# A change to a kernel

A Trainium2 kernel in raw Bass. Each change is traced through the code before it is run; then its result is given, and at the end why.

## The reference

~~~python
import numpy as np
import jax
import jax.numpy as jnp
def _softmax(x, axis=-1):
    return jax.nn.softmax(x, axis=axis)
def _gelu(x):
    return jax.nn.gelu(x, approximate=True)
def _silu(x):
    return jax.nn.silu(x)
def _sigmoid(x):
    return jax.nn.sigmoid(x)
def _layernorm(x, axis=-1, eps=1e-5):
    m = jnp.mean(x, axis=axis, keepdims=True)
    v = jnp.var(x, axis=axis, keepdims=True)
    return (x - m) / jnp.sqrt(v + eps)
def _scatter_add(tgt, idx, src, axis=0):
    return tgt.at[idx].add(src)
def _segment_sum(src, seg, n):
    return jax.ops.segment_sum(src, seg, n)
kernel_name = 'mk_adj_resnorm_d1_adj_512_8852c8'
def setup_inputs(seed: int = 0):
    np.random.seed(seed)
    _w = jnp.asarray
    def _rec_inputs():
        import jax
        import jax.numpy as jnp
        _gk = jax.random.key(seed)
        x = -0.000929 + 1 * jax.random.normal(jax.random.fold_in(_gk, 1), (8, 2048, 512), jnp.float32)
        _a = jax.random.bernoulli(jax.random.fold_in(_gk, 2), 0.0078125, (2048, 2048))
        adj = _a.astype(jnp.int32)
        return x, adj
    x, adj = _rec_inputs()
    def _L0_gnn_setup():
        import jax, jax.numpy as jnp
        import numpy as np
        B, K, DIN, DOUT = (32, 64, 512, 512)
        key = jax.random.key(seed)
        k1, k2, k3, k4 = jax.random.split(key, 4)
        x = jax.random.normal(k1, (B, K, DIN), dtype=jnp.float32)
        adj = jax.random.randint(k2, (K, K), 0, 2, dtype=jnp.int32)
        W = jax.random.normal(k3, (DOUT, 2 * DIN), dtype=jnp.float32) * 0.02
        b = jax.random.normal(k4, (DOUT,), dtype=jnp.float32) * 0.02
        return {'x': x, 'adj': adj, 'W': W, 'b': b}
    _L0_gnn_all = _L0_gnn_setup()
    _L0_gnn_in = {k: v for k, v in _L0_gnn_all.items() if k in ('W', 'b', )}
    del _L0_gnn_all
    return {
        "x": x,
        "adj": adj,
        "L0_gnn_W": _L0_gnn_in["W"],
        "L0_gnn_b": _L0_gnn_in["b"],
    }
def reference(x, adj, L0_gnn_W, L0_gnn_b):
    import jax
    import jax.numpy as jnp
    def _L0_gnn_ref(x, adj, W, b):
        import jax, jax.numpy as jnp
        import numpy as np
        B, K, DIN, DOUT = (32, 64, 512, 512)
        Din = x.shape[-1]
        Wi, Wj = (W[:, :Din], W[:, Din:])
        mi = jnp.einsum('bkd,od->bko', x, Wi)
        mj = jnp.einsum('bkd,od->bko', x, Wj)
        a = adj.astype(x.dtype)
        deg = a.sum(axis=1)
        out = deg[None, :, None] * (mi + b) + jnp.einsum('ij,bjo->bio', a, mj)
        return out
    x = _layernorm(x + _L0_gnn_ref(x, adj, L0_gnn_W, L0_gnn_b), axis=-1)
    return x
_drawn_inputs = setup_inputs
def setup_inputs(seed=0):
    import zlib
    import numpy as np
    out = dict(_drawn_inputs(seed))
    spreads = {}
    factors = {}
    for name, (base, spread) in spreads.items():
        noise = np.random.default_rng([zlib.crc32(name.encode()), seed]).standard_normal(out[name].shape)
        drawn = base * np.exp(spread * noise) if base else spread * noise
        out[name] = jnp.asarray(drawn.astype(out[name].dtype))
    for name, factor in factors.items():
        out[name] = (out[name] * factor).astype(out[name].dtype)
    return out
~~~

## The kernel

This version passes the check below.

~~~python
import concourse.bass as bass
from concourse import mybir
from contextlib import ExitStack
def bass_adj_resnorm(nc, x, xt, adjt, wt, b, out):
    fp32 = mybir.dt.float32
    fp32r = mybir.dt.float32r
    bf16 = mybir.dt.bfloat16
    i32 = mybir.dt.int32
    u32 = mybir.dt.uint32
    i8 = mybir.dt.int8
    ALU = mybir.AluOpType
    ACT = mybir.ActivationFunctionType
    AX = mybir.AxisListType
    NB, N, D = x.shape
    DO = wt.shape[2]
    P = 128
    NT = N // P
    DK = D // P
    IB = N // DO
    TPB = DO // P
    GT = 4
    AB = 4
    NG = NT // GT
    NP = NT // 2
    TILES = NB * NT
    WARM_UP = 48
    LN = 7
    EPS = 1e-5
    HI_BITS = 0xFFFFF000
    S = 4096.0
    x_tiles = x.rearrange("b (t p) d -> (b t) p d", p=P)
    out_tiles = out.rearrange("b (t p) d -> (b t) p d", p=P)
    ctx = ExitStack()
    with ctx:
        def sb(name, shape, dt):
            return ctx.enter_context(nc.sbuf_tensor(name, shape, dt))
        def pb(name):
            return ctx.enter_context(nc.psum_tensor(name, [P, 512], fp32))
        def sem(name):
            return ctx.enter_context(nc.semaphore(name))
        mi_dram = nc.dram_tensor("mi_dram", [TILES, P, DO], fp32, kind="Internal").ap()
        adjT8 = sb("adjT8", [P, NT, N], i8)
        adjT = [sb(f"adjT{s}", [P, NT, P], fp32r) for s in range(2)]
        mj_hi = sb("mj_hi", [P, NT, DO], fp32r)
        mj_lo = sb("mj_lo", [P, NT, DO], fp32r)
        W_hi = sb("W_hi", [P, 2 * DK, DO], fp32r)
        W_lo = sb("W_lo", [P, 2 * DK, DO], fp32r)
        W_df = sb("W_df", [P, 2 * DK, DO], fp32r)
        x_raw = [sb(f"x_raw{s}", [P, D], fp32) for s in range(2)]
        x_top = sb("x_top", [P, D], fp32)
        x_hi = [sb(f"x_hi{s}", [P, D], fp32r) for s in range(2)]
        x_lo = [sb(f"x_lo{s}", [P, D], fp32r) for s in range(2)]
        x_df = [sb(f"x_df{s}", [P, D], fp32r) for s in range(2)]
        cross = [sb(f"cross{h}", [P, DO], fp32) for h in range(2)]
        mj = sb("mj", [P, DO], fp32)
        mi = sb("mi", [P, DO], fp32)
        mi_in = [sb(f"mi_in{s}", [P, DO], fp32) for s in range(2)]
        r = [sb(f"r{s}", [P, D], fp32) for s in range(GT)]
        adj_in = [sb(f"adj_in{s}", [P, DO], i32) for s in range(AB)]
        deg_part = sb("deg_part", [P, DO], fp32)
        bias = sb("bias", [P, DO], fp32)
        deg = sb("deg", [P, NT], fp32)
        ones = sb("ones", [P, 2], fp32)
        warm = sb("warm", [P, P], bf16)
        stats = sb("stats", [P, 6], fp32)
        mean_var = sb("mean_var", [P, 2], fp32)
        var_eps = sb("var_eps", [P, 1], fp32)
        std = sb("std", [P, 1], fp32)
        inv0 = sb("inv0", [P, 1], fp32)
        newton = sb("newton", [P, 2], fp32)
        inv_std = sb("inv_std", [P, 1], fp32)
        main_ps = [pb(f"main_ps{h}") for h in range(2)]
        cross_ps = [pb(f"cross_ps{h}") for h in range(2)]
        agg_ps = [pb(f"agg_ps{s}") for s in range(2)]
        deg_ps = pb("deg_ps")
        w_stage = [r[0], r[1], r[2], r[3], mi_in[0], mi_in[1], deg_part, mi]
        w_top = [mj, cross[1]]
        w_loaded = [sem(f"w_loaded{c}") for c in range(2 * DK)]
        w_top_ready = sem("w_top_ready")
        w_hi_ready = sem("w_hi_ready")
        w_lo_ready = sem("w_lo_ready")
        w_ready = sem("w_ready")
        b_loaded = sem("b_loaded")
        x_loaded = [sem(f"x_loaded{s}") for s in range(2)]
        x_top_ready = sem("x_top_ready")
        x_rest_ready = sem("x_rest_ready")
        x_parts_ready = sem("x_parts_ready")
        x_df_ready = sem("x_df_ready")
        cross_done = sem("cross_done")
        cross_ready = sem("cross_ready")
        main_done = sem("main_done")
        mj_ready = sem("mj_ready")
        mj_hi_ready = sem("mj_hi_ready")
        mj_lo_ready = sem("mj_lo_ready")
        mi_ready = sem("mi_ready")
        mi_stored = sem("mi_stored")
        mi_loaded = [sem(f"mi_loaded{s}") for s in range(2)]
        r_loaded = [sem(f"r_loaded{s}") for s in range(GT)]
        adj_loaded = [sem(f"adj_loaded{s}") for s in range(AB)]
        adj_cast = sem("adj_cast")
        deg_part_ready = sem("deg_part_ready")
        deg_in_psum = sem("deg_in_psum")
        deg_ready = sem("deg_ready")
        adjT_ready = sem("adjT_ready")
        zeroed = sem("zeroed")
        mib_ready = sem("mib_ready")
        res_ready = sem("res_ready")
        agg_done = sem("agg_done")
        sum_ready = sem("sum_ready")
        ln_step = sem("ln_step")
        std_ready = sem("std_ready")
        norm_ready = sem("norm_ready")
        out_stored = [sem(f"out_stored{s}") for s in range(GT)]
        block = ctx.enter_context(nc.Block())
        CHUNKS = IB * NT
        PROJ_CHUNKS = 2
        AGG_CHUNKS = [0, 3, 3, 3, 3, 2, 2, 4, 4, 4, 4, 0, 0, 0, 0, 0]
        def agg_chunks(i):
            first = PROJ_CHUNKS * NT + sum(AGG_CHUNKS[:i])
            return range(first, first + AGG_CHUNKS[i])
        def over_batches(eng, batch):
            batch(0)
            with eng.Fori(1, NB - 1) as bt:
                batch(bt)
            batch(NB - 1)
        def over_groups(eng, zero, final, group):
            if zero:
                for g in range(NG):
                    group(g)
            elif final:
                with eng.Fori(0, NG - 1) as g:
                    group(g)
                group(NG - 1)
            else:
                with eng.Fori(0, NG) as g:
                    group(g)
        def known(*v):
            return all(isinstance(a, int) for a in v)
        @block.sync
        def _(sp):
            def load_chunk(c):
                if c >= AB:
                    sp.wait_ge(adj_cast, c - AB + 1)
                    sp.wait_ge(deg_part_ready, c - AB + 1)
                sp.dma_start(adj_in[c % AB][:, :], adjt[c // NT, c % NT]).then_inc(adj_loaded[c % AB], 16)
            sp.dma_start(x_raw[0][:, :], xt[0]).then_inc(x_loaded[0], 16)
            for c in range(DK, 2 * DK):
                sp.dma_start(w_stage[c][:, :], wt[c]).then_inc(w_loaded[c], 16)
            sp.dma_start(x_raw[1][:, :], xt[1]).then_inc(x_loaded[1], 16)
            for c in range(DK):
                sp.dma_start(w_stage[c][:, :], wt[c]).then_inc(w_loaded[c], 16)
            sp.dma_start(bias[:, :], b.partition_broadcast(P)).then_inc(b_loaded, 16)
            for c in range(AB):
                load_chunk(c)
            def load_mi(m, u):
                sp.dma_start(mi_in[u % 2][:, :], mi_dram[m]).then_inc(mi_loaded[u % 2], 16)
            def load_r(m, u):
                sp.dma_start(r[u][:, :], x_tiles[m]).then_inc(r_loaded[u], 16)
            def batch(bt):
                zero = known(bt) and bt == 0
                base = NT * bt
                def proj(g):
                    for u in range(GT):
                        n = base + GT * g + u
                        if zero:
                            for c in range(PROJ_CHUNKS * (GT * g + u), PROJ_CHUNKS * (GT * g + u + 1)):
                                load_chunk(c + AB)
                        sp.wait_ge(mi_ready, n + 1)
                        sp.dma_start(mi_dram[n], mi[:, :]).then_inc(mi_stored, 16)
                over_groups(sp, zero, False, proj)
                sp.wait_ge(mi_stored, 16 * (base + 2))
                for u in range(2):
                    load_mi(base + u, u)
                for u in range(GT - 1):
                    if not zero:
                        sp.wait_ge(out_stored[u], 16 * NG * bt)
                    load_r(base + u, u)
                def agg(g):
                    for u in range(GT):
                        i = GT * g + u
                        m = base + i
                        begin = known(g) and g == 0
                        ending = known(g) and g == NG - 1
                        if begin and u == 0:
                            sp.wait_ge(mi_stored, 16 * (base + NT))
                        if not (ending and u >= GT - 2):
                            sp.wait_ge(res_ready, m + 1)
                            load_mi(m + 2, u)
                        if not (ending and u >= 1):
                            if not (zero and begin and u == 0):
                                sp.wait_ge(out_stored[(u + 3) % GT], 16 * (NG * bt + g + (u + 3) // GT))
                            load_r(m + 3, (u + 3) % GT)
                        if zero:
                            for c in agg_chunks(i):
                                if c + AB < CHUNKS:
                                    load_chunk(c + AB)
                        sp.wait_ge(norm_ready, m + 1)
                        sp.dma_start(out_tiles[m], r[u][:, :]).then_inc(out_stored[u], 16)
                agg(0)
                if zero:
                    for g in range(1, NG - 1):
                        agg(g)
                else:
                    with sp.Fori(1, NG - 1) as g:
                        agg(g)
                agg(NG - 1)
            over_batches(sp, batch)
            for u in range(GT):
                sp.wait_ge(out_stored[u], 16 * NG * NB)
        @block.gpsimd
        def _(pool):
            pool.memset(warm[:, :], 0.0).then_inc(zeroed, 1)
            pool.memset(ones[:, :], 1.0).then_inc(zeroed, 1)
            def difference(n, s):
                pool.wait_ge(x_parts_ready, 2 * n + 2)
                pool.tensor_tensor(x_df[s][:, :], x_top[:, :], x_lo[s][:, :].bitcast(fp32),
                                   ALU.subtract).then_inc(x_df_ready, 1)
            def rest_of_mj(n, t):
                pool.wait_ge(mj_hi_ready, n + 1)
                pool.tensor_tensor(mj_lo[:, bass.ds(t, 1), :].rearrange("p t d -> p (t d)"), mj[:, :],
                                   mj_hi[:, bass.ds(t, 1), :].rearrange("p t d -> p (t d)").bitcast(fp32),
                                   ALU.subtract).then_inc(mj_lo_ready, 1)
            def add_bias(m, u, turn):
                pool.wait_ge(mi_loaded[u % 2], turn)
                pool.tensor_tensor(mi_in[u % 2][:, :], mi_in[u % 2][:, :], bias[:, :], ALU.add).then_inc(mib_ready, 1)
            difference(0, 0)
            def batch(bt):
                zero = known(bt) and bt == 0
                final = known(bt) and bt == NB - 1
                def proj(g):
                    for u in range(GT):
                        n = NT * bt + GT * g + u
                        if not (final and known(g) and g == NG - 1 and u == GT - 1):
                            difference(n + 1, (u + 1) % 2)
                        rest_of_mj(n, GT * g + u)
                over_groups(pool, zero, final, proj)
                if zero:
                    pool.wait_ge(b_loaded, 16)
                with pool.Fori(0, NP) as k:
                    for u in range(2):
                        add_bias(NT * bt + 2 * k + u, u, 16 * (NP * bt + k + 1))
            over_batches(pool, batch)
        @block.tensor
        def _(pe):
            def project(n, s, h, first):
                half = 1 - h
                if first and h == 0:
                    pe.wait_ge(w_ready, DK)
                if first and h == 1:
                    pe.wait_ge(w_ready, 2 * DK)
                if h == 0:
                    pe.wait_ge(x_df_ready, n + 1)
                if not first:
                    pe.wait_ge(cross_ready, 2 * n - 1 + h)
                for k in range(DK):
                    last = nc.tensor.matmul(cross_ps[h][:, :], x_df[s][:, k * P:(k + 1) * P],
                                            W_df[:, half * DK + k, :], start=(k == 0), stop=(k == DK - 1))
                last.then_inc(cross_done, 1)
                if first and h == 0:
                    pe.wait_ge(w_hi_ready, DK)
                if first and h == 1:
                    pe.wait_ge(w_hi_ready, 2 * DK)
                if not first:
                    pe.wait_ge(mj_ready if h == 0 else mi_ready, n)
                for k in range(DK):
                    nc.tensor.matmul(main_ps[h][:, :], x_hi[s][:, k * P:(k + 1) * P],
                                     W_hi[:, half * DK + k, :], start=(k == 0), stop=False)
                    last = nc.tensor.matmul(main_ps[h][:, :], x_lo[s][:, k * P:(k + 1) * P],
                                            W_lo[:, half * DK + k, :], start=False, stop=(k == DK - 1))
                last.then_inc(main_done, 1)
            def degrees(q):
                pe.wait_ge(deg_part_ready, NT * (q + 1))
                for t in range(TPB):
                    last = nc.tensor.matmul(deg_ps[:, 2 * t:2 * t + 2], deg_part[:, t * P:(t + 1) * P], ones[:, :],
                                            start=True, stop=True)
                last.then_inc(deg_in_psum, 1)
            def aggregate(bt, i, s, first, wait_free):
                m = NT * bt + i
                if wait_free:
                    pe.wait_ge(sum_ready, m - 1)
                pe.wait_ge(adjT_ready, m + 1)
                if first:
                    pe.wait_ge(mj_lo_ready, NT * bt + NT - 1)
                for j in range(NT):
                    if first and j == NT - 1:
                        pe.wait_ge(mj_lo_ready, NT * bt + NT)
                    for part in (mj_hi, mj_lo):
                        last = nc.tensor.matmul(agg_ps[s][:, :], adjT[s][:, j, :], part[:, j, :],
                                                start=(j == 0 and part is mj_hi),
                                                stop=(j == NT - 1 and part is mj_lo))
                last.then_inc(agg_done, 1)
            def batch(bt):
                zero = known(bt) and bt == 0
                final = known(bt) and bt == NB - 1
                def proj(g):
                    for u in range(GT):
                        n = NT * bt + GT * g + u
                        for h in range(2):
                            project(n, u % 2, h, zero and known(g) and g == 0 and u == 0)
                            if zero and g == 2 and u == 0 and h == 0:
                                degrees(0)
                over_groups(pe, zero, False, proj)
                if zero:
                    for i in range(NT):
                        if i == 1:
                            degrees(1)
                        if i == 7:
                            degrees(2)
                        if i == 11:
                            degrees(3)
                        aggregate(0, i, i % 2, i == 0, i >= 2)
                else:
                    for i in range(2):
                        aggregate(bt, i, i, i == 0, True)
                    with pe.Fori(1, NP) as k:
                        for i in range(2):
                            aggregate(bt, 2 * k + i, i, False, True)
            pe.wait_ge(zeroed, 2)
            with pe.Fori(0, WARM_UP // 4) as _:
                for _ in range(4):
                    nc.tensor.matmul(agg_ps[0][:, 0:P], warm[:, :], warm[:, :], start=True, stop=True)
            over_batches(pe, batch)
        @block.scalar
        def _(act):
            def copy_w_hi(c, order):
                act.wait_ge(w_top_ready, order + 1)
                nc.scalar.activation(W_hi[:, c, :], w_top[order % 2][:, :], ACT.Copy).then_inc(w_hi_ready, 1)
            def parts(n, s):
                act.wait_ge(x_top_ready, n + 1)
                if not (known(n) and n < 2):
                    act.wait_ge(main_done, 2 * n - 2)
                nc.scalar.activation(x_hi[s][:, :], x_top[:, :], ACT.Copy).then_inc(x_parts_ready, 1)
                act.wait_ge(x_rest_ready, n + 1)
                nc.scalar.activation(x_lo[s][:, :], x_raw[s][:, :], ACT.Copy, scale=S).then_inc(x_parts_ready, 1)
            def load_x(n, s):
                act.wait_ge(x_parts_ready, 2 * n - 2)
                act.dma_start(x_raw[s][:, :], xt[n]).then_inc(x_loaded[s], 16)
            def take_cross(n, h):
                act.wait_ge(cross_done, 2 * n + 1 + h)
                if not (known(n) and n == 0):
                    act.wait_ge(mj_ready if h == 0 else mi_ready, n)
                elif h == 1:
                    act.wait_ge(w_ready, 2 * DK)
                    act.wait_ge(w_hi_ready, 2 * DK)
                nc.scalar.activation(cross[h][:, :], cross_ps[h][:, :], ACT.Copy).then_inc(cross_ready, 1)
            def top_of_mj(n, t):
                act.wait_ge(mj_ready, n + 1)
                nc.scalar.activation(mj_hi[:, bass.ds(t, 1), :].rearrange("p t d -> p (t d)"), mj[:, :],
                                     ACT.Copy).then_inc(mj_hi_ready, 1)
            def cast_chunk(c):
                s = c % AB
                act.wait_ge(adj_loaded[s], 16 * (c // AB + 1))
                q, j = c // NT, c % NT
                nc.scalar.activation(adjT8[:, j, q * DO:(q + 1) * DO], adj_in[s][:, :], ACT.Copy).then_inc(adj_cast, 1)
            def widen(i, s, chunks):
                if chunks is not None:
                    act.wait_ge(adj_cast, chunks)
                nc.scalar.activation(adjT[s][:, :, :], adjT8[:, :, bass.ds(i * P, P)], ACT.Copy).then_inc(adjT_ready, 1)
            def root(m):
                act.wait_ge(ln_step, LN * m + 3)
                nc.scalar.activation(std[:, :], var_eps[:, :], ACT.Sqrt).then_inc(std_ready, 1)
            for order in range(DK):
                copy_w_hi(DK + order, order)
            parts(0, 0)
            load_x(2, 0)
            for order in range(DK):
                copy_w_hi(order, DK + order)
            def batch(bt):
                zero = known(bt) and bt == 0
                final = known(bt) and bt == NB - 1
                def proj(g):
                    last_group = known(g) and g == NG - 1
                    for u in range(GT):
                        t = GT * g + u
                        n = NT * bt + t
                        if not (final and last_group and u == GT - 1):
                            parts(n + 1, (u + 1) % 2)
                        take_cross(n, 0)
                        if not (final and last_group and u >= GT - 3):
                            load_x(n + 3, (u + 1) % 2)
                        if zero:
                            cast_chunk(PROJ_CHUNKS * t)
                        take_cross(n, 1)
                        top_of_mj(n, t)
                        if zero:
                            cast_chunk(PROJ_CHUNKS * t + 1)
                        if last_group and u in (0, 2):
                            widen(u // 2, u // 2, NT if zero else None)
                over_groups(act, zero, True, proj)
                if zero:
                    for i in range(NT):
                        for c in agg_chunks(i):
                            cast_chunk(c)
                        if i < NT - 2:
                            act.wait_ge(agg_done, i + 1)
                            widen(i + 2, i % 2, NT * ((i + 2) // TPB + 1))
                        root(i)
                else:
                    with act.Fori(0, NP - 1) as k:
                        for i in range(2):
                            m = NT * bt + 2 * k + i
                            act.wait_ge(agg_done, m + 1)
                            widen(2 * k + i + 2, i, None)
                            root(m)
                    for i in range(2):
                        root(NT * bt + NT - 2 + i)
            over_batches(act, batch)
        @block.vector
        def _(dve):
            def split_w(c, order):
                top = w_top[order % 2]
                dve.wait_ge(w_loaded[c], 16)
                if order >= 2:
                    dve.wait_ge(w_hi_ready, order - 1)
                    dve.wait_ge(w_ready, order - 1)
                nc.vector.tensor_scalar(top[:, :].bitcast(u32), w_stage[c][:, :].bitcast(u32),
                                        HI_BITS, None, ALU.bitwise_and).then_inc(w_top_ready, 1)
                dve.wait_ge(w_top_ready, order + 1)
                nc.vector.tensor_tensor(W_lo[:, c, :], w_stage[c][:, :], top[:, :], ALU.subtract).then_inc(w_lo_ready, 1)
                dve.wait_ge(w_lo_ready, order + 1)
                nc.vector.scalar_tensor_tensor(W_df[:, c, :], top[:, :], 1.0 / S, W_lo[:, c, :].bitcast(fp32),
                                               ALU.mult, ALU.subtract).then_inc(w_ready, 1)
            def split_x(n, s, turn):
                dve.wait_ge(x_loaded[s], turn)
                if not (known(n) and n == 0):
                    dve.wait_ge(x_parts_ready, 2 * n)
                    dve.wait_ge(x_df_ready, n)
                nc.vector.tensor_scalar(x_top[:, :].bitcast(u32), x_raw[s][:, :].bitcast(u32),
                                        HI_BITS, None, ALU.bitwise_and).then_inc(x_top_ready, 1)
                dve.wait_ge(x_top_ready, n + 1)
                nc.vector.tensor_tensor(x_raw[s][:, :], x_raw[s][:, :], x_top[:, :],
                                        ALU.subtract).then_inc(x_rest_ready, 1)
            def combine_mj(n):
                dve.wait_ge(main_done, 2 * n + 1)
                dve.wait_ge(cross_ready, 2 * n + 1)
                if not (known(n) and n == 0):
                    dve.wait_ge(mj_lo_ready, n)
                else:
                    dve.wait_ge(w_hi_ready, 2 * DK)
                nc.vector.scalar_tensor_tensor(mj[:, :], main_ps[0][:, :], 1.0 + 1.0 / S, cross[0][:, :],
                                               ALU.mult, ALU.subtract).then_inc(mj_ready, 1)
            def combine_mi(n):
                dve.wait_ge(main_done, 2 * n + 2)
                dve.wait_ge(cross_ready, 2 * n + 2)
                if not (known(n) and n == 0):
                    dve.wait_ge(mi_stored, 16 * n)
                nc.vector.scalar_tensor_tensor(mi[:, :], main_ps[1][:, :], 1.0 + 1.0 / S, cross[1][:, :],
                                               ALU.mult, ALU.subtract).then_inc(mi_ready, 1)
            def count_chunk(c):
                s = c % AB
                dve.wait_ge(adj_loaded[s], 16 * (c // AB + 1))
                if c == 0:
                    dve.wait_ge(w_ready, 2 * DK)
                if c % NT == 0:
                    if c:
                        dve.wait_ge(deg_in_psum, c // NT)
                    nc.vector.tensor_copy(deg_part[:, :], adj_in[s][:, :]).then_inc(deg_part_ready, 1)
                else:
                    dve.wait_ge(deg_part_ready, c)
                    nc.vector.tensor_tensor(deg_part[:, :], deg_part[:, :], adj_in[s][:, :],
                                            ALU.add).then_inc(deg_part_ready, 1)
            def take_degrees(q):
                dve.wait_ge(deg_in_psum, q + 1)
                nc.vector.tensor_copy(deg[:, q * TPB:(q + 1) * TPB],
                                      deg_ps[:, 0:2 * TPB].rearrange("p (t c) -> p t c", c=2)[:, :, 0]
                                      ).then_inc(deg_ready, 1)
            def residual(m, i, u, turn):
                dve.wait_ge(mib_ready, m + 1)
                dve.wait_ge(r_loaded[u], turn)
                if known(m) and m < NT:
                    dve.wait_ge(deg_ready, m // TPB + 1)
                nc.vector.scalar_tensor_tensor(r[u][:, :], mi_in[u % 2][:, :], deg[:, bass.ds(i, 1)], r[u][:, :],
                                               ALU.mult, ALU.add).then_inc(res_ready, 1)
            def normalise(m, u, s):
                dve.wait_ge(res_ready, m + 1)
                dve.wait_ge(agg_done, m + 1)
                nc.vector.tensor_tensor(r[u][:, :], agg_ps[s][:, :], r[u][:, :], ALU.add).then_inc(sum_ready, 1)
                dve.drain()
                nc.vector.bn_stats(stats[:, :], r[u][:, :]).then_inc(ln_step, 1)
                dve.drain()
                nc.vector.bn_aggr(mean_var[:, :], stats[:, :]).then_inc(ln_step, 1)
                dve.wait_ge(ln_step, LN * m + 2)
                nc.vector.tensor_scalar_add(var_eps[:, :], mean_var[:, 1:2], EPS).then_inc(ln_step, 1)
                dve.wait_ge(std_ready, m + 1)
                nc.vector.reciprocal(inv0[:, :], std[:, :]).then_inc(ln_step, 1)
                dve.wait_ge(ln_step, LN * m + 4)
                nc.vector.scalar_tensor_tensor(newton[:, 0:1], inv0[:, :], var_eps[:, :], inv0[:, :],
                                               ALU.mult, ALU.mult).then_inc(ln_step, 1)
                dve.wait_ge(ln_step, LN * m + 5)
                nc.vector.tensor_scalar(newton[:, 1:2], newton[:, 0:1], -0.5, 1.5,
                                        ALU.mult, ALU.add).then_inc(ln_step, 1)
                dve.wait_ge(ln_step, LN * m + 6)
                nc.vector.tensor_tensor(inv_std[:, :], inv0[:, :], newton[:, 1:2], ALU.mult).then_inc(ln_step, 1)
                dve.wait_ge(ln_step, LN * m + 7)
                nc.vector.tensor_scalar(r[u][:, :], r[u][:, :], mean_var[:, 0:1], inv_std[:, :],
                                        ALU.subtract, ALU.mult).then_inc(norm_ready, 1)
            split_w(DK, 0)
            split_x(0, 0, 16)
            for order in range(1, DK):
                split_w(DK + order, order)
            for order in range(DK):
                split_w(order, DK + order)
            split_x(1, 1, 16)
            def batch(bt):
                zero = known(bt) and bt == 0
                final = known(bt) and bt == NB - 1
                def proj(g):
                    for u in range(GT):
                        t = GT * g + u
                        n = NT * bt + t
                        combine_mj(n)
                        if not (final and known(g) and g == NG - 1 and u >= GT - 2):
                            split_x(n + 2, u % 2, 16 * (NP * bt + 2 * g + u // 2 + 2))
                        if zero:
                            count_chunk(PROJ_CHUNKS * t)
                        combine_mi(n)
                        if zero:
                            count_chunk(PROJ_CHUNKS * t + 1)
                        if zero and g == 3 and u == 1:
                            take_degrees(0)
                over_groups(dve, zero, final, proj)
                base = NT * bt
                residual(base, 0, 0, 16 * (NG * bt + 1))
                def agg(g):
                    for u in range(GT):
                        i = GT * g + u
                        m = base + i
                        if zero:
                            for c in agg_chunks(i):
                                count_chunk(c)
                            if i == 2:
                                take_degrees(1)
                            if i == 7:
                                take_degrees(2)
                            if i == 11:
                                take_degrees(3)
                        ending = known(g) and g == NG - 1 and u == GT - 1
                        if not ending:
                            residual(m + 1, i + 1, (u + 1) % GT, 16 * (NG * bt + g + 1 + (u + 1) // GT))
                        normalise(m, u, u % 2)
                if zero:
                    for g in range(NG):
                        agg(g)
                else:
                    with dve.Fori(0, NG - 1) as g:
                        agg(g)
                    agg(NG - 1)
            over_batches(dve, batch)
def kernel(**inputs):
    import numpy as _np
    import concourse.bacc as _bacc
    from concourse import mybir as _mybir
    from concourse.bass_utils import run_bass_kernel_spmd as _run
    x = _np.asarray(inputs["x"])
    adj = _np.asarray(inputs["adj"])
    w = _np.asarray(inputs["L0_gnn_W"])
    nb, n, d = x.shape
    do = w.shape[0]
    p = 128
    laid = {
        "x": x,
        "xt": x.reshape(nb * n // p, p, d // p, p).transpose(0, 3, 2, 1).reshape(nb * n // p, p, d),
        "adjt": adj.reshape(n // do, do, n // p, p).transpose(0, 2, 3, 1),
        "wt": w.reshape(do, 2 * d // p, p).transpose(1, 2, 0),
        "b": _np.asarray(inputs["L0_gnn_b"]),
    }
    nc = _bacc.Bacc("TRN2", target_bir_lowering=False, num_devices=1, dynamic_dma_scratch_size=4096)
    arrays, args = {}, []
    for name in ("x", "xt", "adjt", "wt", "b"):
        a = _np.ascontiguousarray(laid[name])
        arrays[f"in_{name}"] = a
        args.append(nc.dram_tensor(f"in_{name}", a.shape, _mybir.dt.from_np(a.dtype), kind="ExternalInput").ap())
    args.append(nc.dram_tensor("out_0", x.shape, _mybir.dt.float32, kind="ExternalOutput").ap())
    bass_adj_resnorm(nc, *args)
    r = _run(nc, [arrays], core_ids=[0])
    return r.results[0]["out_0"]
~~~

## The check

Each version is built for the chip and then run in the instruction-level simulator with its race detector on. The run must end, and the outputs must be finite and agree with the reference within bounds. A version can fail by a data race, a semaphore race, a deadlock, NaN or inf, wrong values, a read of memory that it has not written, or a refusal by the build. The simulator fills memory that was never written with NaN and refuses most reads of bytes that still belong to an earlier tile. The race detector takes semaphore waits and drains, with what follows from them, as order. Queue order serves between TensorE's matmuls and transposes, except in the row-tile case below; on another engine it does not order a compute instruction's write after an earlier compute instruction's read, whatever the distance. It also counts as data races, when nothing orders them, two engines on one PSUM bank and 32-partition quadrant, reads included; two matmuls from different row tiles of one tiling mode into one bank and quadrant; and two Pool instructions in which different Q7 cores both read or both write the same 16 partitions, the cores being counted from each operand's start partition. A wait on an engine's compute instruction covers its earlier compute instructions. Most reads of SBUF or PSUM bytes last written under another tensor's name are refused, padding included.

## Change 1, to the kernel above

~~~diff
--- before.py
+++ after.py
@@ -24,7 +24,8 @@
     NP = NT // 2
     TILES = NB * NT
     WARM_UP = 48
-    LN = 7
+    LN = 8
+    DH = DO // 2
     EPS = 1e-5
     HI_BITS = 0xFFFFF000
     S = 4096.0
@@ -62,7 +63,7 @@
         deg = sb("deg", [P, NT], fp32)
         ones = sb("ones", [P, 2], fp32)
         warm = sb("warm", [P, P], bf16)
-        stats = sb("stats", [P, 6], fp32)
+        stats = sb("stats", [P, 2, 6], fp32)
         mean_var = sb("mean_var", [P, 2], fp32)
         var_eps = sb("var_eps", [P, 1], fp32)
         std = sb("std", [P, 1], fp32)
@@ -105,7 +106,9 @@
         zeroed = sem("zeroed")
         mib_ready = sem("mib_ready")
         res_ready = sem("res_ready")
+        agg_half_done = sem("agg_half_done")
         agg_done = sem("agg_done")
+        half_sum_ready = sem("half_sum_ready")
         sum_ready = sem("sum_ready")
         ln_step = sem("ln_step")
         std_ready = sem("std_ready")
@@ -281,13 +284,17 @@
                 pe.wait_ge(adjT_ready, m + 1)
                 if first:
                     pe.wait_ge(mj_lo_ready, NT * bt + NT - 1)
-                for j in range(NT):
-                    if first and j == NT - 1:
-                        pe.wait_ge(mj_lo_ready, NT * bt + NT)
-                    for part in (mj_hi, mj_lo):
-                        last = nc.tensor.matmul(agg_ps[s][:, :], adjT[s][:, j, :], part[:, j, :],
-                                                start=(j == 0 and part is mj_hi),
-                                                stop=(j == NT - 1 and part is mj_lo))
+                for half in range(2):
+                    cols = slice(DH * half, DH * (half + 1))
+                    for j in range(NT):
+                        if first and half == 0 and j == NT - 1:
+                            pe.wait_ge(mj_lo_ready, NT * bt + NT)
+                        for part in (mj_hi, mj_lo):
+                            last = nc.tensor.matmul(agg_ps[s][:, cols], adjT[s][:, j, :], part[:, j, cols],
+                                                    start=(j == 0 and part is mj_hi),
+                                                    stop=(j == NT - 1 and part is mj_lo))
+                    if half == 0:
+                        last.then_inc(agg_half_done, 1)
                 last.then_inc(agg_done, 1)
             def batch(bt):
                 zero = known(bt) and bt == 0
@@ -357,7 +364,7 @@
                     act.wait_ge(adj_cast, chunks)
                 nc.scalar.activation(adjT[s][:, :, :], adjT8[:, :, bass.ds(i * P, P)], ACT.Copy).then_inc(adjT_ready, 1)
             def root(m):
-                act.wait_ge(ln_step, LN * m + 3)
+                act.wait_ge(ln_step, LN * m + 4)
                 nc.scalar.activation(std[:, :], var_eps[:, :], ACT.Sqrt).then_inc(std_ready, 1)
             for order in range(DK):
                 copy_w_hi(DK + order, order)
@@ -473,25 +480,31 @@
                                                ALU.mult, ALU.add).then_inc(res_ready, 1)
             def normalise(m, u, s):
                 dve.wait_ge(res_ready, m + 1)
+                dve.wait_ge(agg_half_done, m + 1)
+                nc.vector.tensor_tensor(r[u][:, 0:DH], agg_ps[s][:, 0:DH], r[u][:, 0:DH],
+                                        ALU.add).then_inc(half_sum_ready, 1)
+                dve.wait_ge(half_sum_ready, m + 1)
+                nc.vector.bn_stats(stats[:, 0, :], r[u][:, 0:DH]).then_inc(ln_step, 1)
                 dve.wait_ge(agg_done, m + 1)
-                nc.vector.tensor_tensor(r[u][:, :], agg_ps[s][:, :], r[u][:, :], ALU.add).then_inc(sum_ready, 1)
+                nc.vector.tensor_tensor(r[u][:, DH:DO], agg_ps[s][:, DH:DO], r[u][:, DH:DO],
+                                        ALU.add).then_inc(sum_ready, 1)
+                dve.wait_ge(sum_ready, m + 1)
+                nc.vector.bn_stats(stats[:, 1, :], r[u][:, DH:DO]).then_inc(ln_step, 1)
                 dve.drain()
-                nc.vector.bn_stats(stats[:, :], r[u][:, :]).then_inc(ln_step, 1)
-                dve.drain()
-                nc.vector.bn_aggr(mean_var[:, :], stats[:, :]).then_inc(ln_step, 1)
-                dve.wait_ge(ln_step, LN * m + 2)
+                nc.vector.bn_aggr(mean_var[:, :], stats[:, :, :]).then_inc(ln_step, 1)
+                dve.wait_ge(ln_step, LN * m + 3)
                 nc.vector.tensor_scalar_add(var_eps[:, :], mean_var[:, 1:2], EPS).then_inc(ln_step, 1)
                 dve.wait_ge(std_ready, m + 1)
                 nc.vector.reciprocal(inv0[:, :], std[:, :]).then_inc(ln_step, 1)
-                dve.wait_ge(ln_step, LN * m + 4)
+                dve.wait_ge(ln_step, LN * m + 5)
                 nc.vector.scalar_tensor_tensor(newton[:, 0:1], inv0[:, :], var_eps[:, :], inv0[:, :],
                                                ALU.mult, ALU.mult).then_inc(ln_step, 1)
-                dve.wait_ge(ln_step, LN * m + 5)
+                dve.wait_ge(ln_step, LN * m + 6)
                 nc.vector.tensor_scalar(newton[:, 1:2], newton[:, 0:1], -0.5, 1.5,
                                         ALU.mult, ALU.add).then_inc(ln_step, 1)
-                dve.wait_ge(ln_step, LN * m + 6)
+                dve.wait_ge(ln_step, LN * m + 7)
                 nc.vector.tensor_tensor(inv_std[:, :], inv0[:, :], newton[:, 1:2], ALU.mult).then_inc(ln_step, 1)
-                dve.wait_ge(ln_step, LN * m + 7)
+                dve.wait_ge(ln_step, LN * m + 8)
                 nc.vector.tensor_scalar(r[u][:, :], r[u][:, :], mean_var[:, 0:1], inv_std[:, :],
                                         ALU.subtract, ALU.mult).then_inc(norm_ready, 1)
             split_w(DK, 0)
~~~

### Trace

1. The hunks in order.
- Constants: `LN` goes from 7 to 8; `DH = DO // 2` = 256.
- `stats` grows from [128, 6] to [128, 2, 6] fp32, 24 more bytes per partition.
- New semaphores `agg_half_done` and `half_sum_ready`.
- `aggregate`: the accumulation into `agg_ps[s]` splits into two groups, columns 0:256 and 256:512; the last matmul of half 0 increments `agg_half_done`, the last of half 1 increments `agg_done`.
- `root`: the wait on `ln_step` moves to `LN * m + 4`.
- `normalise`: the add and `bn_stats` are done per half, one drain goes, and the later `ln_step` waits shift by one.

2. Where the two halves lie. `pb` allocates `[P, 512]` fp32, 2048 bytes per partition. The Trainium skill, "PSUM — Partial Sum Buffer", gives a bank as 2 KiB, 512 fp32 values, and says that two engines on one bank and quadrant collide even at disjoint columns. The seven PSUM tensors of 2 KiB each fit the eight banks. Half 0 is bytes 0 to 1023 of `agg_ps[s]` and half 1 is bytes 1024 to 2047. Both cover all 128 partitions, so all four quadrants of one bank.

3. The TensorE stream for m = 0, s = 0. The waits are `adjT_ready >= 1` and `mj_lo_ready >= 15`. Half 0 issues 32 matmuls (j = 0 to 15, `mj_hi` and `mj_lo`) into `agg_ps[0][:, 0:256]`, with `mj_lo_ready >= 16` before j = 15. The 32nd carries `then_inc(agg_half_done, 1)`, making it 1. Half 1 follows with 32 matmuls into `agg_ps[0][:, 256:512]`. Its only candidate wait, `if first and half == 0 and j == NT - 1`, is false for half 1, so no wait stands between the two halves. The 64th matmul increments `agg_done` to 1. Each matmul carries at most one increment, since `last` after the loop is the final matmul of half 1.

4. The VectorE stream for m = 0. `normalise(0, 0, 0)` waits `res_ready >= 1` and `agg_half_done >= 1`, then runs `tensor_tensor(r[u][:, 0:DH], agg_ps[s][:, 0:DH], r[u][:, 0:DH], ALU.add)`. Is this read of `agg_ps[0]` ordered against the half 1 matmuls into the same tensor? It is ordered after matmul 32 only. For it to come after matmul 64, VectorE would need `agg_done >= 1`, and `dve.wait_ge(agg_done, m + 1)` now stands after this add. For it to come before matmul 33, TensorE would need a wait that covers this add, for example one on `half_sum_ready`, and no wait stands between the two halves; the only wait on `half_sum_ready` is `dve.wait_ge(half_sum_ready, m + 1)`.

5. Could earlier VectorE waits imply the order indirectly? Before `normalise(0)`, VectorE runs `residual(0)` and `residual(1)`; `AGG_CHUNKS[0]` is 0, so no `count_chunk`. These wait on `mib_ready`, `r_loaded` and `deg_ready >= 1`. `mib_ready` follows `mi_loaded`, which follows `mi_stored`, and so leads back to `main_done` of the projection. `deg_ready` leads to `degrees(0)`, issued during the projection at g = 2. All of these are TensorE instructions before `aggregate(0, 0, ...)`. `degrees(1)` comes after that aggregate on the TensorE queue, but VectorE waits for it only at i = 2, in `take_degrees(1)`. Nothing orders the VectorE read against matmuls 33 to 64, so two engines are unordered on one bank and quadrant, which the check counts as a data race.

6. Middle and last trips. For m = 21 (bt = 1, k = 2, i = 1, s = 1), TensorE waits `sum_ready >= 20` and `adjT_ready >= 22`, both before half 0. VectorE reads `agg_ps[1][:, 0:256]` at `agg_half_done >= 22` with half 1 free to run. For m = 127 the wait is `agg_half_done >= 128`, with the same gap. The conflict recurs on all 128 tiles.

7. Accumulation flags. `start=(j == 0 and part is mj_hi)` is true once in each half. Does the second start damage half 0? The same PSUM page says such a matmul clears the written-bits of the whole bank but not the data, and warns about two groups open at once. Here half 0 has issued its `stop` matmul before half 1 starts, and matmuls complete in program order. No later matmul adds to columns 0:256 until m + 2 starts afresh. The values in half 0 survive.

8. Reuse of `agg_ps[s]`. Tile m waits `sum_ready >= m - 1`, the increment on the second add of tile m - 2. For m = 2 that is the value 1, from tile 0. A wait on an engine's compute instruction covers its earlier compute instructions, so the first add of tile 0 is covered too. `pe.wait_ge(sum_ready, m - 1)` closes this.

9. `ln_step` counts. Per tile the increments are `bn_stats` half 0 (1), `bn_stats` half 1 (2), `bn_aggr` (3), `var_eps` (4), `reciprocal` (5), first Newton step (6), second (7), `inv_std` (8). That is eight, matching `LN = 8`. The waits +3, +5, +6, +7, +8 each name the producer just before, and `root` waits +4, the write of `var_eps`. For m = 127 the last wait is 8 × 127 + 8 = 1024, the total count. All increments come from VectorE alone, in its queue order.

10. `stats` and the removed drain. Both slices `stats[:, 0, :]` and `stats[:, 1, :]` are written in `normalise` before `bn_aggr`, with `dve.drain()` between. The drain removed after the add is replaced by `wait_ge(half_sum_ready, m + 1)` and `wait_ge(sum_ready, m + 1)`, which order each `bn_stats` after its add. The overwrite of `stats[:, 0, :]` for tile m + 1 follows `wait_ge(ln_step, LN * m + 3)` on the `bn_aggr` that read it. Whether `bn_aggr` accepts a [128, 2, 6] input, the Trainium skill does not say.

11. Operands and the remaining readers. Each new add takes one PSUM input and one SBUF input on VectorE, fp32, writing SBUF; the slices start at bytes 0 and 1024. Each matmul writes 256 columns, inside one bank, from an fp32r slice `part[:, j, cols]`. `widen` overwrites `adjT[s]` after `agg_done >= m + 1`, still the last reader of `adjT[s]`. `mj_hi` and `mj_lo` are rewritten in the next batch after `mj_ready`, which follows `main_done` from matmuls queued behind the aggregates. No new wait points back at its own producer: `agg_half_done` depends only on what `agg_done` depended on, so no cycle is added.

12. Weighing. Counts, flags, initial writes and buffer reuse close on printed lines. One fault stands: the VectorE read of `agg_ps[s][:, 0:DH]` after `agg_half_done` is unordered against the TensorE writes to `agg_ps[s][:, DH:DO]`, same bank, all four quadrants. It is a missing order in the program and holds on every schedule, first at m = 0. A refusal of the new `bn_aggr` shape would come earlier but rests on nothing printed. The forecast is a data race on the PSUM bank of `agg_ps[0]`.

Verdict before the run: it fails with a data race (chance of passing: 3 in 100).

### Result

The version failed with a data race.

~~~text
PsumBankConflict: PSUM bank conflict (core 0): DVE READ(agg_ps0) and the earlier PE WRITE(agg_ps0) both use PSUM bank 4, partitions 0-31, and nothing orders them: the earlier instruction is PE instruction #500 and engine DVE is only synchronized with PE instructions through #468.
Prior Instruction I-1730 :  PE Matmult out=[dt.float32@agg_ps0_set+256:[[512, 128], [1, 256]]] in=[dt.float32r@mj_lo_set+7936:[[8192, 128], [1, 256]], dt.float32r@adjT0_set+1920:[[2048, 128], [1, 128]]] start_tensor_calc=False stop_tensor_calc=True tile_size=(128, 128) tile_position=(0, 0)  update:S[agg_done]++1
Current Instruction I-5174 : DVE TensorTensor wait:S[agg_half_done]>=1 out=[dt.float32@r0_set:[[512, 128], [1, 256]]] in=[dt.float32@agg_ps0_set:[[512, 128], [1, 256]], dt.float32@r0_set:[[512, 128], [1, 256]]] op=AluOpType.add  update:S[half_sum_ready]++1
~~~

## Trying a fix

Step 4 found this: the DVE add at agg_half_done>=1 reads agg_ps0, bank 4, synchronized only through PE #468, while #500 is the last half-1 matmul. The repair must give half 1 another bank; nine exceed eight, so idle main_ps[s] serves, guarded by mi_ready and sum_ready.

~~~diff
--- before.py
+++ after.py
@@ -287,9 +287,12 @@
                 for half in range(2):
                     cols = slice(DH * half, DH * (half + 1))
+                    acc = (agg_ps, main_ps)[half][s]
+                    if half == 1:
+                        pe.wait_ge(mi_ready, NT * bt + NT)
                     for j in range(NT):
                         if first and half == 0 and j == NT - 1:
                             pe.wait_ge(mj_lo_ready, NT * bt + NT)
                         for part in (mj_hi, mj_lo):
-                            last = nc.tensor.matmul(agg_ps[s][:, cols], adjT[s][:, j, :], part[:, j, cols],
+                            last = nc.tensor.matmul(acc[:, cols], adjT[s][:, j, :], part[:, j, cols],
                                                     start=(j == 0 and part is mj_hi),
                                                     stop=(j == NT - 1 and part is mj_lo))
@@ -307,4 +310,6 @@
                             if zero and g == 2 and u == 0 and h == 0:
                                 degrees(0)
+                if not zero:
+                    pe.wait_ge(sum_ready, NT * bt)
                 over_groups(pe, zero, False, proj)
                 if zero:
@@ -487,5 +492,5 @@
                 nc.vector.bn_stats(stats[:, 0, :], r[u][:, 0:DH]).then_inc(ln_step, 1)
                 dve.wait_ge(agg_done, m + 1)
-                nc.vector.tensor_tensor(r[u][:, DH:DO], agg_ps[s][:, DH:DO], r[u][:, DH:DO],
+                nc.vector.tensor_tensor(r[u][:, DH:DO], main_ps[s][:, DH:DO], r[u][:, DH:DO],
                                         ALU.add).then_inc(sum_ready, 1)
                 dve.wait_ge(sum_ready, m + 1)
~~~

While DVE reads half 0 in agg_ps[s], half 1 fills main_ps[s]; tile m + 2 returns to both only after sum_ready reaches m + 1. The wait on mi_ready puts the last projection reads before half 1, and sum_ready >= NT * bt puts the last sums before the next projection. Neither wait depends on later TensorE work, so a deadlock is unlikely. No bank is added. The remaining risk is a fault in the half statistics that the first race hid. Chance of passing: 90 in 100.

The patched version passed the check.

The run confirms that the patch cures the fault in the simulator, bounds included; the patched version was not run on a chip. The overlap inside a tile stays. Given up is overlap at a batch boundary: `pe.wait_ge(sum_ready, NT * bt)` also holds back the first `cross_ps` matmuls, which never touch `main_ps`, so it could stand after them. No run tested either new wait alone. The fix says that the repair must give half 1 another bank, which is too strong: `dve.wait_ge(agg_done, m + 1)` before the first add would also order the read after half 1, but it would take back the overlap inside the tile.

## Why change 1 failed

The rule comes from the Trainium skill, "PSUM — Partial Sum Buffer": two engines on one bank and quadrant collide even at disjoint columns. In the original kernel `dve.wait_ge(agg_done, m + 1)` stood before the only read of `agg_ps[s]`.

By that page a chip would raise `PSUM_COLLISION` where the two accesses overlap in time, and the reader would mostly get wrong data; not run on a chip.

The trace in hindsight. One detail of step 5 is false: VectorE waits for `degrees(1)` not only at i = 2 in `take_degrees(1)` but already at i = 1, where `count_chunk(32)` runs `dve.wait_ge(deg_in_psum, c // NT)` with the value 2. That wait still comes after `normalise(0, 0, 0)`, so the conclusion of step 5 stands. Steps 2 and 4 decided the case and hold. The doubt of steps 10 and 12, whether `bn_aggr` accepts a [128, 2, 6] input, is settled for the build and the simulator: the failing version was built and ran into `normalise`, and the patched version keeps that line and passed.

To carry over. When a change leaves the accesses of two engines among TensorE, VectorE and ScalarE to PSUM unordered, check that they lie in different banks or quadrants, or order them; disjoint columns of one 2 KiB bank can still collide.
